# A change to a kernel

A Trainium2 kernel in raw Bass. Each change is traced through the code before it is run; then its result is given, and at the end why.

## The inputs

The reference program's inputs, by name, type and shape:

~~~text
x: float32 [4, 192, 128, 128]
L0_conv_temperature: float32 [4, 1, 1]
L0_conv_qkv_w: float32 [576, 192, 1, 1, 1]
L0_conv_qkv_dw_w: float32 [576, 1, 3, 3, 3]
L0_conv_proj_w: float32 [192, 192, 1, 1, 1]
L0_conv_fc_w: float32 [9, 12, 1, 1, 1]
L0_conv_fc_b: float32 [9]
L0_conv_dep_w: float32 [192, 9, 3, 3, 3]
L0_conv_dep_b: float32 [192]
L0_conv_gate_w1: float32 [96, 192, 1, 1]
L0_conv_gate_b1: float32 [96]
L0_conv_gate_w2: float32 [1, 96, 1, 1]
L0_conv_gate_b2: float32 [1]
L1_conv_Wk: float32 [192, 192]
L1_conv_Wv: float32 [192, 192]
L1_conv_Wr: float32 [192, 192]
L1_conv_Wo: float32 [192, 192]
L1_conv_ln_g: float32 [192]
L1_conv_ln_b: float32 [192]
L1_conv_w_decay: float32 [192]
L1_conv_u: float32 [192]
~~~

## The kernel

This version passes the check below. Parts that the changes do not touch are left out, as marked.

~~~python
# ... lines 1 to 3 stand in the diff
F = mybir.dt.float32
ALU = mybir.AluOpType
ACT = mybir.ActivationFunctionType
AX = mybir.AxisListType
B, C, H, W = 4, 192, 128, 128
HW = H * W
HEADS, CPG = 4, 48
C3 = 3 * C
G3 = 3 * HEADS
GROUPS = 32
CG = C // GROUPS
HALF = C // 2
ROW = C3 * W
PAD_IMG = (H + 2) * ROW
GN_EPS = 1e-5
LN_EPS = 1e-5
def wait(engine, sem, value):
    if isinstance(value, int) and value <= 0:
        return
    engine.wait_ge(sem, value)
def own_wait(engine, passed):
    engine.sem_inc(passed, 1)
class Stage:
    def __init__(self, nc, name):
        self.nc, self.name, self.ctx, self.sems = nc, name, ExitStack(), []
# ... lines 29 to 34 left out
    def sb(self, name, shape):
        return self.ctx.enter_context(self.nc.sbuf_tensor(f"{self.name}_{name}", shape, F))
    def ps(self, name, shape):
        return self.ctx.enter_context(self.nc.psum_tensor(f"{self.name}_{name}", shape, F))
    def sem(self, name):
        self.sems.append(self.nc.alloc_semaphore(f"{self.name}_{name}"))
        return self.sems[-1]
    def block(self):
        return self.ctx.enter_context(self.nc.Block())
# ... lines 44 to 50 left out
def tile_column(sp, dst, src, sem, second=None):
# ... lines 52 to 56 left out
def group_stats(nc, x, stat0):
    LOAD, BN = 4096, 512
    PER = CG * HW
    NL = PER // LOAD
    xg = x.rearrange("b (g c) h w -> (b g) (c h w)", g=GROUPS)
    with Stage(nc, "gs") as st:
# ... lines 63 to 68 left out
        reduced, aggregated, rooted, scaled, stored = map(st.sem, ("reduced", "aggregated", "rooted", "scaled", "stored"))
        block = st.block()
        @block.sync
        def _(sp):
            for n in range(2):
                sp.dma_start(xt[:, n, :], xg[:, n * LOAD:(n + 1) * LOAD]).then_inc(loaded[n], 16)
            with sp.Fori(1, NL // 2) as i:
                for h in range(2):
                    sp.wait_ge(reduced, 2 * i + h - 1)
                    sp.dma_start(xt[:, h, :], xg[:, bass.ds((2 * i + h) * LOAD, LOAD)]).then_inc(loaded[h], 16)
# ... lines 79 to 82 left out
        def _(dve):
            with dve.Fori(0, NL // 2) as i:
                for h in range(2):
                    dve.wait_ge(loaded[h], 16 * i + 16)
                    for k in range(LOAD // BN):
                        last = nc.vector.bn_stats(bn[:, bass.ds((2 * i + h) * (LOAD // BN * 6) + 6 * k, 6)],
                                                  xt[:, h, k * BN:(k + 1) * BN])
                    last.then_inc(reduced, 1)
            dve.wait_ge(reduced, NL)
            nc.vector.bn_aggr(mv[:, :], bn[:, :]).then_inc(aggregated, 1)
            dve.wait_ge(aggregated, 1)
            nc.vector.tensor_scalar(out[:, 1:2], mv[:, 1:2], GN_EPS, None, ALU.add).then_inc(aggregated, 1)
# ... lines 95 to 99 left out
            nc.vector.tensor_copy(wide[:, :, :], out[:, :].rearrange("p (a s) -> p a s", a=1).to_broadcast([128, CG, 2])).then_inc(scaled, 1)
# ... lines 101 to 104 left out
def by_row(ap):
    return ap.rearrange("p (r w) -> p r w", w=W)
def depthwise_consts(nc, ctx):
    return [ctx.enter_context(nc.sbuf_tensor(f"keep_{name}", shape, F))
            for name, shape in (("tw", [128, 6 * C, 3]), ("wv", [128, C // 64, 9]), ("mask", [128, H + 1]))]
def pointwise(nc, x, stat0, w1t, gate_b1, w2t, gate_b2, u, gate_sums, dww, turned_w, consts, d):
    M, NM = 112, 6
    T, SUB = 1024, 512
# ... lines 113 to 116 left out
    with Stage(nc, "pw") as st:
# ... lines 118 to 129 left out
        g0 = st.sb("g0", [128, SUB])
# ... lines 131 to 133 left out
        tw, wv, mask = consts
        zero = st.sb("zero", [128, ROW // 128])
        early, masked = st.sem("early"), st.sem("masked")
        weights, spread, gsum_stored, passed = map(st.sem, ("weights", "spread", "gsum_stored", "passed"))
        loaded = [st.sem(f"loaded{h}") for h in range(2)]
        stored = [st.sem(f"stored{h}") for h in range(2)]
        normed, product, by_act, by_dve = map(st.sem, ("normed", "product", "by_act", "by_dve"))
        NWL = 16 * 14
        P, A, D = 2 * NM + 1, 7, 9
        RT, RS = T // W, SUB // W
# ... lines 144 to 149 left out
        def rows_back(lo, h, e, m, q):
            top = RT - 1 - q * RS
            stop = top - RS
            rows = slice(top, stop if stop >= 0 else None, -1)
            return ut[lo:M, h, e, m, :].rearrange("p (r w) -> p r w", w=W)[:, rows, :]
        block = st.block()
        def load(sp, j, h):
            tile_loads(sp, xt[:, h], xv, h, bass.ds(j * T, T), loaded[h])
        def store(sp, j, h):
# ... lines 159 to 161 left out
            own_wait(sp, passed)
            back = (NJ - 1 - j) * T
            for e in range(2):
                b = 2 * h + e
                sp.dma_start(u[0:FIRST, b, bass.ds(back, T)], ut[HALF:M, h, e, 0, :]).then_inc(stored[h], 16)
                sp.dma_start(u[FIRST:C3, b, bass.ds(back, T)].rearrange("(m p) t -> p m t", p=M),
                             ut[:, h, e, 1:NM, :]).then_inc(stored[h], 16)
        @block.sync
        def _(sp):
            for h in range(2):
                load(sp, 0, h)
# ... lines 173 to 178 left out
            sp.dma_start(b2[:, :], bass.AP(gate_b2.tensor, 0, [[0, 128], [1, 1]])).then_inc(weights, 16)
            for h in range(2):
                sp.sem_inc(stored[h], 1)
            def turn(j, last):
                for h in range(2):
                    if not last:
                        sp.wait_ge(normed, 2 * j + h + 1)
                        own_wait(sp, passed)
                        load(sp, j + 1, h)
                    store(sp, j, h)
# ... lines 189 to 197 left out
        def _(pool):
            pool.wait_ge(weights, NWL)
            nc.gpsimd.memset(zero[:, :], 0.0).then_inc(masked, 1)
            def norm(j):
                for h in range(2):
                    pool.wait_ge(loaded[h], 64 * (j + 1))
                    pool.wait_ge(product, products(2 * j + h - 2, 1, NM))
                    own_wait(pool, passed)
# ... lines 206 to 211 left out
            for p in range(3):
                pool.dma_start(tw[p:128:3, :, :].rearrange("p m i -> p (m i)"),
                               bass.AP(turned_w.tensor, p * 18 * C, [[0, len(range(p, 128, 3))], [1, 18 * C]])).then_inc(early, 16)
# ... lines 215 to 217 left out
            for b in range(B):
                for at in (0, PAD_IMG - ROW):
                    pool.dma_start(d[b, at:at + ROW].rearrange("(p n) -> p n", p=128), zero[:, :]).then_inc(early, 16)
            nc.gpsimd.memset(mask[:, :], 1.0).then_inc(masked, 1)
            for k, (sign, base) in enumerate(((1, 2 - H), (-1, H))):
                pool.wait_ge(masked, k + 2)
                nc.gpsimd.affine_select(out=mask[:, :], in_=mask[:, :], compare_op=ALU.is_ge, fill=0.0, base=base,
                                        pattern=[[sign, H + 1]], channel_multiplier=sign).then_inc(masked, 1)
# ... lines 226 to 230 left out
        def _(pe):
            mm = nc.tensor.matmul
            pe.sem_inc(product, P * 2)
            pe.wait_ge(weights, NWL)
            pe.wait_ge(spread, 1)
            with pe.Fori(0, NJ) as j:
                for h in range(2):
                    n = 2 * j + h
                    pe.wait_ge(normed, n + 1)
                    for q in range(2):
# ... lines 241 to 244 left out
                        for first in range(0, NM, NBANK):
# ... lines 246 to 253 left out
                            for m in range(first, first + NBANK):
# ... lines 255 to 259 left out
                                last.then_inc(product, 1)
# ... lines 261 to 264 left out
                    last.then_inc(product, 1)
        @block.scalar
        def _(act):
            act.sem_inc(by_act, A)
            act.wait_ge(weights, NWL)
            with act.Fori(0, NJ) as j:
                for h in range(2):
                    n = 2 * j + h
                    for q in range(2):
                        act.wait_ge(product, products(n, q, 0))
# ... lines 275 to 279 left out
                        for m in (2, 4):
                            act.wait_ge(product, products(n, q, m))
# ... lines 282 to 284 left out
                    act.wait_ge(product, products(n, 1, NM))
# ... lines 286 to 288 left out
        def _(dve):
            dve.sem_inc(by_dve, D)
            dve.wait_ge(weights, NWL)
            nc.vector.tensor_copy(w2r[:, :], w2[:, :].to_broadcast([HALF, 32])).then_inc(spread, 1)
            with dve.Fori(0, NJ) as j:
                for h in range(2):
                    n = 2 * j + h
                    dve.wait_ge(stored[h], 64 * j + 1)
                    for q in range(2):
                        dve.wait_ge(product, products(n, q, 0))
# ... lines 299 to 301 left out
                        for m in (1, 3, 5):
                            dve.wait_ge(product, products(n, q, m))
# ... lines 304 to 307 left out
                    own_wait(dve, passed)
                    nc.vector.tensor_scalar(g0[:, :], sg[:, :], 0.0, None, ALU.max, ALU.add,
                                            accum_out=gs[:, bass.ds(n, 1)]).then_inc(by_dve, 1)
def depthwise(nc, u, consts, d):
    GC = 8
    CQK = 2 * C
    NG = CQK // GC
    TW = H + 1
    GW = 3 * GC
    VC = 64
    NV = C // VC
    VR = 16
    NR = H // 2 // VR
    S = NV * NR
    assert B * S == NG and NR % 2 == 0
    tw, wv, mask = consts
    uv = u.rearrange("c b (h w) -> h (c b) w", w=W)
    with Stage(nc, "dw") as st:
        it = st.sb("it", [128, 2, GC * B, W + 2])
# ... lines 327 to 331 left out
        built, padded, passed = map(st.sem, ("built", "padded", "passed"))
# ... lines 333 to 336 left out
        product, by_act, tapped = map(st.sem, ("product", "by_act", "tapped"))
        block = st.block()
        def load(sp, n, h):
            for k in range(4):
                sp.dma_start(it[:, h, k * GC:(k + 1) * GC, 1:W + 1],
                             uv[:, bass.ds(n * (GC * B) + k * GC, GC), :]).then_inc(loaded[h], 16)
        def build(engine, n, h):
            rows = bass.ds(n * GW, GW) if not isinstance(n, int) else slice(n * GW, (n + 1) * GW)
# ... lines 345 to 348 left out
        def store(act, n, h):
            act.wait_ge(by_act, GC * (n + 2))
            own_wait(act, passed)
            for b in range(B):
                img = d[b, ROW:ROW + C3 * HW].rearrange("(c h w) -> h c w", h=H, w=W)
                act.dma_start(img[:, bass.ds(n * GC, GC), :], ot[:, h, :, b * W:(b + 1) * W]).then_inc(stored[h], 16)
        def v_loads(k):
            return sum(2 + (r % NR in (0, NR - 1)) for r in k)
        def load_v(sp, b, k):
            g, r = divmod(k, NR)
            c0 = CQK + VC * g
            for half in range(2):
                lo = H // 2 * half + VR * r - 1
                first, last = max(lo, 0), min(lo + VR + 2, H)
                part = slice(VC * half, VC * half + VC)
                src = u[c0:c0 + VC, b, first * W:last * W].rearrange("c (h w) -> c h w", w=W)
                sp.dma_start(vi[part, k % 2, first - lo:last - lo, 1:W + 1], src).then_inc(v_loaded[k % 2], 16)
                if last - first < VR + 2:
                    slot = 0 if lo < 0 else VR + 1
                    sp.dma_start(vi[part, k % 2, slot, 1:W + 1],
                                 d[0, 0:VC * W].rearrange("(p w) -> p w", w=W)).then_inc(v_loaded[k % 2], 16)
        def store_v(sp, b, k):
            g, r = divmod(k, NR)
            c0 = CQK + VC * g
# ... lines 373 to 378 left out
        def _(sp):
# ... lines 380 to 384 left out
            def turns(b, last):
                for k in range(S):
                    n, h = S * b + k, k % 2
                    sp.wait_ge(product, GC * (n + 1))
# ... lines 389 to 391 left out
                    own_wait(sp, passed)
                    if not (last and k >= S - 2):
                        load_v(sp, b if k < S - 2 else b + 1, (k + 2) % S)
                    store_v(sp, b, k)
            with sp.Fori(0, B - 1) as b:
# ... lines 397 to 402 left out
        def _(pool):
            for ten in (it, vi):
                nc.gpsimd.memset(ten[:, :, :, 0:1], 0.0)
                last = nc.gpsimd.memset(ten[:, :, :, W + 1:W + 2], 0.0)
            last.then_inc(padded, 1)
        @block.tensor
        def _(pe):
            with pe.Fori(0, NG // 2) as i:
                for h in range(2):
# ... lines 412 to 414 left out
                    for c in range(GC):
                        pe.wait_ge(by_act, GC * n + c + 1)
                        for dx in range(3):
                            mm = nc.tensor.matmul(po[c][:, :].rearrange("p (b w) -> p b w", b=B),
                                                  tt[:, h, 3 * c + dx, 0:H],
                                                  it[:, h, B * c:B * (c + 1), dx:dx + W],
                                                  start=dx == 0, stop=dx == 2)
                        mm.then_inc(product, 1)
        @block.scalar
        def _(act):
# ... lines 425 to 427 left out
            with act.Fori(0, NG // 2) as i:
                for h in range(2):
                    n = 2 * i + h
                    act.wait_ge(stored[h], 16 * B * i + 1)
                    for c in range(GC):
                        act.wait_ge(product, GC * n + c + 1)
                        nc.scalar.activation(ot[:, h, c, :], po[c][:, :], ACT.Copy).then_inc(by_act, 1)
                    store(act, n, h)
        @block.vector
        def _(dve):
            for h in range(2):
                build(nc.vector, h, h)
            def turns(b, last):
                for k in range(S):
                    g, h, n = k // NR, k % 2, S * b + k
                    dve.wait_ge(v_loaded[h], 16 * (v_loads(range(h, S, 2)) * b + v_loads(range(h, k + 1, 2))))
                    dve.wait_ge(v_stored[h], 32 * (S // 2 * b + k // 2) + 1)
                    for tap in range(9):
                        dy, dx = divmod(tap, 3)
                        top = VR + 1 - dy
                        rows = slice(top, top - VR if top >= VR else None, -1)
                        src, w = vi[:, h, rows, dx:dx + W], wv[:, g, tap:tap + 1]
                        if tap == 0:
                            nc.vector.tensor_scalar(vo[:, h], src, w, None, ALU.mult).then_inc(tapped, 1)
                        else:
                            dve.wait_ge(tapped, 9 * n + tap)
                            nc.vector.scalar_tensor_tensor(vo[:, h], src, w, vo[:, h], ALU.mult, ALU.add).then_inc(tapped, 1)
                    if not (last and k >= S - 2):
                        dve.wait_ge(product, GC * (n + 1))
                        own_wait(dve, passed)
                        build(nc.vector, n + 2, h)
            with dve.Fori(0, B - 1) as b:
                turns(b, False)
            turns(B - 1, True)
def image(d, b):
    return d[b, ROW:ROW + C3 * HW].rearrange("(c t) -> c t", t=HW)
def gram_scores(nc, d, temperature, attn_d):
    QK, NI, E = 2 * CPG, B * HEADS, 24
    NE = QK // E
    with Stage(nc, "gr") as st:
        qk = st.sb("qk", [128, 2, QK, W])
        sq = st.sb("sq", [128, 2, E, W])
# ... lines 470 to 482 left out
        consts, vectors, product, normed, squared, reduced, copied, rooted, scored, small, stored = map(
            st.sem, ("consts", "vectors", "product", "normed", "squared", "reduced", "copied", "rooted", "scored", "small",
                     "stored"))
        block = st.block()
        ND = 8
        @block.sync
        def _(sp):
            sp.dma_start(temp[:, :], bass.AP(temperature.tensor, 0, [[0, CPG], [1, HEADS]])).then_inc(vectors, 16)
            for n in range(NI):
                b, hd = divmod(n, HEADS)
                wait(sp, product, n - 1)
                wait(sp, squared, NE * (n - 1))
                img = image(d, b).rearrange("c (h w) -> h c w", h=H)
                for k in range(2):
                    c0 = k * C + hd * CPG
                    for e in range(0, CPG, 12):
                        sp.dma_start(qk[:, n % 2, k * CPG + e:k * CPG + e + 12, :],
                                     img[:, c0 + e:c0 + e + 12, :]).then_inc(loaded[n % 2], 16)
# ... lines 501 to 504 left out
        def _(pool):
# ... lines 506 to 508 left out
            nc.gpsimd.affine_select(out=ident[:, :], in_=ident[:, :], compare_op=ALU.not_equal, fill=1.0,
                                    base=0, pattern=[[-1, CPG]], channel_multiplier=1).then_inc(consts, 1)
        @block.tensor
        def _(pe):
            pe.wait_ge(consts, 3)
            with pe.Fori(0, B) as b:
                for hd in range(HEADS):
# ... lines 516 to 519 left out
                    for w in range(W):
                        p = 64 * (w % 2)
                        mm = nc.tensor.matmul(pg[h][p:p + CPG, :], qk[:, h, 0:CPG, w], qk[:, h, CPG:QK, w],
                                              start=w < 2, stop=w >= W - 2, skip_group_check=True)
                    mm.then_inc(product, 1)
                    pe.wait_ge(reduced, NE * (HEADS * b + hd + 1))
                    nc.tensor.matmul(pn[h][:, :], ones[:, :], ss[:, h, :], start=True, stop=True).then_inc(normed, 1)
        @block.scalar
        def _(act):
            act.sem_inc(rooted, 2)
            def finish(n):
                h = n % 2
                act.wait_ge(product, n + 1)
                wait(act, scored, n + 1)
                nc.scalar.activation(gb[:, h, :], pg[h][64:64 + CPG, :], ACT.Copy).then_inc(copied, 1)
                act.wait_ge(normed, n + 1)
                nc.scalar.activation(nrm[:, h, :], pn[h][:, :], ACT.Sqrt).then_inc(rooted, 1)
            for n in range(NI):
                h = n % 2
                act.wait_ge(loaded[h], 16 * ND * (n // 2 + 1))
                for e in range(NE):
                    wait(act, reduced, NE * n + e - 1)
# ... lines 542 to 547 left out
        def _(dve):
# ... lines 549 to 551 left out
            def reduce(n):
                for e in range(NE):
                    dve.wait_ge(squared, NE * n + e + 1)
                    wait(dve, normed, n - 1)
                    nc.vector.tensor_reduce(ss[:, n % 2, E * e:E * e + E], sq[:, e % 2, :, :], AX.X, ALU.add).then_inc(reduced, 1)
            def score(n):
                h, hd = n % 2, n % HEADS
                dve.wait_ge(rooted, n + 3)
                nc.vector.tensor_scalar(nrm[:, h, :], nrm[:, h, :], 1e-12, None, ALU.max).then_inc(small, 1)
                dve.wait_ge(product, n + 1)
                nc.vector.tensor_copy(ga[:, :], pg[h][0:CPG, :]).then_inc(small, 1)
                dve.wait_ge(small, 8 * n + 2)
                nc.vector.tensor_tensor(nqd[:, :], nrm[:, h, 0:CPG], ident[:, :], ALU.mult).then_inc(small, 1)
                nc.vector.reciprocal(nrm[:, h, CPG:QK], nrm[:, h, CPG:QK]).then_inc(small, 1)
                dve.wait_ge(small, 8 * n + 4)
                nc.vector.tensor_reduce(nq[:, :], nqd[:, :], AX.X, ALU.add).then_inc(small, 1)
                dve.wait_ge(copied, n + 1)
                nc.vector.tensor_tensor(ga[:, :], ga[:, :], gb[:, h, :], ALU.add).then_inc(small, 1)
                dve.wait_ge(small, 8 * n + 6)
                nc.vector.reciprocal(nq[:, :], nq[:, :]).then_inc(small, 1)
                dve.wait_ge(small, 8 * n + 7)
                nc.vector.scalar_tensor_tensor(a[:, n, :], ga[:, :], nq[:, 0:1], nrm[:, h, CPG:QK], ALU.mult, ALU.mult).then_inc(small, 1)
                dve.wait_ge(small, 8 * n + 8)
                nc.vector.tensor_scalar(a[:, n, :], a[:, n, :], temp[:, hd:hd + 1], None, ALU.mult).then_inc(scored, 1)
            for n in range(NI):
                reduce(n)
                if n:
# ... lines 579 to 587 stand in the diff
    NBANK = 6
    NW = W // S
    RG = B * HEADS * CPG // 128
    RJ = CPG // NB
    with Stage(nc, "bc") as st:
        fcr = st.sb("fcr", [10, G3 + 1])
# ... lines 594 to 599 stand in the diff
        taps = z[0:10, 0, 0:7, :, :].rearrange("p c b w -> p (c b w)")[:, 0:9 * C].rearrange("p (c k) -> p c k", k=9)
        tmp = z[:, 1, 0:6, :, :].rearrange("p c b w -> p (c b w)")[:, 0:C * ROUT].rearrange("p (c j r) -> p c j r", j=JJ, r=ROUT)
        xt = st.sb("xt", [128, 2, CQ, 2 * W])
        a = st.sb("a", [128, RG, CPG])
        tri = st.sb("tri", [128, CPG, CPG])
        gt = st.sb("gt", [128, RG, RJ, CPG])
        eq = st.sb("eq", [128, RG, RJ, CPG])
# ... lines 607 to 641 stand in the diff
            dv = branch_w.rearrange("c o d y x -> o c (d y x)")
            sp.dma_start(taps[0:9, :, :], dv[:, :, 9:18]).then_inc(wl, 16)
            sp.dma_start(taps[9:10, :, 4:5], branch_b.rearrange("(a c k) -> a c k", a=1, k=1),
# ... lines 645 to 651 stand in the diff
            for h in range(2):
                sp.wait_ge(stored[h], 16 * NB)
        @block.gpsimd
        def _(pool):
# ... lines 656 to 706 stand in the diff
            pe.wait_ge(wl, 48)
            for n in range(9):
                wait(pe, rmade, 2 * (n - 1))
                nc.tensor.matmul(pr[n % 2][:, :], fcx[:, :], taps[:, :, n], start=True, stop=True).then_inc(rprod, 1)
            pe.wait_ge(rmade, 19)
            with pe.Fori(0, NB) as i:
                for h in range(2):
                    pe.wait_ge(turned, B * i + 2 * h + 2)
                    for q in range(CQ):
                        pe.wait_ge(added, 2 * CQ * i + CQ * h + q + 1)
                        for dx in range(3):
                            for c4 in range(4):
                                c = 4 * q + c4
                                mm = nc.tensor.matmul(po[q % NBANK][32 * c4:32 * c4 + 32, :, :],
                                                      wc[:, c, dx, :, :].rearrange("p j r -> p (j r)"),
                                                      z[:, h, c, :, dx:dx + W], start=dx == 0, stop=dx == 2,
                                                      skip_group_check=True)
                        mm.then_inc(product, 1)
        @block.vector
        def _(dve):
            dve.wait_ge(wl, 48)
# ... lines 728 to 741 stand in the diff
                dve.wait_ge(rprod, n + 1)
                dve.wait_ge(rmade, 2 * n + 1)
                src = pr[n % 2][:, :].rearrange("p (c j a) -> p c j a", j=JJ, a=1).to_broadcast([128, CPG, JJ, ROUT])
                m = mask[:, dy, :].rearrange("p (a b r) -> p a b r", a=1, b=1).to_broadcast([128, CPG, JJ, ROUT])
                nc.vector.tensor_tensor(tmp, src, m, ALU.mult).then_inc(rmade, 1)
                dve.wait_ge(rmade, 2 * n + 2)
                nc.vector.tensor_tensor(wc[:, :, dx, :, :], wc[:, :, dx, :, :], tmp, ALU.add).then_inc(rmade, 1)
# ... lines 749 to 765 stand in the diff
                ai = a[:, :, :].rearrange("p g (a k) -> p g a k", a=1).to_broadcast([128, RG, RJ, CPG])
                aj = a[:, :, bass.ds(RJ * i, RJ)].rearrange("p g (j a) -> p g j a", a=1).to_broadcast([128, RG, RJ, CPG])
                tj = tri[:, bass.ds(RJ * i, RJ), :].rearrange("p (a j) k -> p a j k", a=1).to_broadcast([128, RG, RJ, CPG])
                dve.wait_ge(cmp, n)
                own_wait(dve, passed)
                nc.vector.tensor_tensor(gt[:, :, :, :], ai, aj, ALU.is_gt).then_inc(cmp, 1)
                nc.vector.tensor_tensor(eq[:, :, :, :], ai, aj, ALU.is_equal).then_inc(cmp, 1)
                dve.wait_ge(cmp, n + 2)
                own_wait(dve, passed)
                nc.vector.tensor_tensor(eq[:, :, :, :], eq[:, :, :, :], tj, ALU.mult).then_inc(cmp, 1)
                dve.wait_ge(cmp, n + 3)
                nc.vector.tensor_tensor(gt[:, :, :, :], gt[:, :, :, :], eq[:, :, :, :], ALU.add).then_inc(cmp, 1)
                dve.wait_ge(cmp, n + 4)
# ... lines 779 to 802 stand in the diff
    NS = gate_sums.shape[1]
    with Stage(nc, "aw") as st:
        a = st.sb("a", [CPG, NI, CPG])
        e = st.sb("e", [CPG, NI, CPG])
        rank = st.sb("rank", [CPG, NI, CPG])
        mx = st.sb("mx", [CPG, NI])
        sm = st.sb("sm", [CPG, NI])
        gsum = st.sb("gsum", [1, NS])
        g1 = st.sb("g1", [1, 1])
        ones = st.sb("ones", [1, CPG])
        kk = st.sb("kk", [CPG, 1])
        pj = st.sb("pj", [CPG, HEADS, C])
        ptt = st.sb("ptt", [CPG, NI, C])
        pk = st.ps("pk", [CPG, 1])
        po = [st.ps(f"p{k}", [CPG, C]) for k in range(2)]
        loaded, step, kb, product, copied, expd, stored = map(
            st.sem, ("loaded", "step", "kb", "product", "copied", "expd", "stored"))
        block = st.block()
        @block.sync
        def _(sp):
            sp.dma_start(a[:, :, :], attn_d.rearrange("(n c) k -> c n k", c=CPG)).then_inc(loaded, 16)
            sp.dma_start(rank[:, :, :], rank_d.rearrange("(n c) k -> c n k", c=CPG)).then_inc(loaded, 16)
            sp.dma_start(gsum[:, :], gate_sums).then_inc(loaded, 16)
            sp.dma_start(pj[:, :, :], projt.rearrange("(h c) o -> c h o", h=HEADS)).then_inc(loaded, 16)
            for b in range(B):
                sp.wait_ge(copied, HEADS * (b + 1))
# ... lines 829 to 831 left out
        def _(dve):
            nc.vector.memset(ones[:, :], 1.0)
            dve.wait_ge(loaded, 64)
            nc.vector.tensor_reduce(g1[:, :], gsum[:, :], AX.X, ALU.add).then_inc(step, 1)
            nc.vector.tensor_reduce(mx[:, :], a[:, :, :], AX.X, ALU.max).then_inc(step, 1)
            dve.wait_ge(step, 2)
            nc.vector.tensor_tensor(a[:, :, :], a[:, :, :], mx[:, :].rearrange("p (n a) -> p n a", a=1).to_broadcast([CPG, NI, CPG]),
                                    ALU.subtract).then_inc(step, 1)
            dve.wait_ge(kb, 1)
            nc.vector.tensor_scalar(kk[:, :], pk[:, :], float(CPG) / (B * HW), -1.0, ALU.mult, ALU.add).then_inc(step, 1)
# ... lines 842 to 847 left out
            nc.vector.tensor_reduce(sm[:, :], e[:, :, :], AX.X, ALU.add).then_inc(step, 1)
# ... lines 849 to 851 left out
            nc.vector.tensor_tensor(e[:, :, :], e[:, :, :], sm[:, :].rearrange("p (n a) -> p n a", a=1).to_broadcast([CPG, NI, CPG]),
                                    ALU.mult).then_inc(step, 1)
            for n in range(NI):
                dve.wait_ge(product, n + 1)
                nc.vector.tensor_copy(ptt[:, n, :], po[n % 2][:, :]).then_inc(copied, 1)
# ... lines 857 to 862 left out
        def _(pe):
# ... lines 864 to 866 left out
            for n in range(NI):
                wait(pe, copied, n - 1)
                nc.tensor.matmul(po[n % 2][:, :], e[:, n, :], pj[:, n % HEADS, :], start=True, stop=True).then_inc(product, 1)
def apply_attention(nc, x, d, t, pt_d, x1, stat1):
    T, SUB = 1024, 512
# ... lines 872 to 874 left out
    with Stage(nc, "ap") as st:
# ... lines 876 to 887 left out
        weights, passed = st.sem("weights"), st.sem("passed")
# ... lines 889 to 892 left out
        product, added, consts, step, avg, rooted, s_stored, counted = map(
            st.sem, ("product", "added", "consts", "step", "avg", "rooted", "s_stored", "counted"))
        block = st.block()
        xv = x.rearrange("b (m p) h w -> b p m (h w)", m=2)
        tv = t.rearrange("j g (p r) (q b w) -> b (j g) q p r w", r=8, b=2, w=W)
        x1v = x1.rearrange("b (m p) t -> b p m t", m=2)
        def load(sp, j, b):
            v = image(d, b)[2 * C:3 * C, bass.ds(j * T, T)].rearrange("(k p) t -> p k t", k=2)
            sp.dma_start(vt[:, b % 2, :, :], v).then_inc(loaded[b % 2], 16)
            sp.dma_start(xt[:, b % 2, :, :], xv[b, :, :, bass.ds(j * T, T)]).then_inc(loaded[b % 2], 16)
        def load_t(act, j, b):
            for q in range(C // 16):
                m, p = divmod(16 * q, HALF)
                src = tv[b % 2, bass.ds(2 * j + b // 2, 1), q].rearrange("a p r w -> (a p) r w")
                act.dma_start(tt[p:p + 16, b % 2, m, :].rearrange("p (r w) -> p r w", w=W), src).then_inc(t_loaded[b % 2], 16)
        @block.sync
        def _(sp):
# ... lines 910 to 913 left out
            load(sp, 0, 0)
            load(sp, 0, 1)
            def turn(j, last):
                for b in range(B):
                    if not (last and b >= 2):
                        sp.wait_ge(added, 4 * (4 * j + b + 2))
                        own_wait(sp, passed)
                        load(sp, j if b < 2 else j + 1, (b + 2) % B)
                    sp.wait_ge(added, 4 * (4 * j + b + 2))
                    own_wait(sp, passed)
                    sp.dma_start(x1v[b, :, :, bass.ds(j * T, T)], xo[:, b % 2, :, :]).then_inc(stored[b % 2], 16)
            with sp.Fori(0, NJ - 1) as j:
                turn(j, False)
            turn(NJ - 1, True)
# ... lines 928 to 934 left out
        def _(pe):
            pe.wait_ge(weights, 16 * B)
            with pe.Fori(0, NJ) as j:
                for b in range(B):
                    n = 4 * j + b
                    pe.wait_ge(loaded[b % 2], 32 * (2 * j + b // 2 + 1))
                    for q in range(2):
                        for m in range(2):
# ... lines 943 to 946 left out
                            mm.then_inc(product, 1)
# ... lines 948 to 952 left out
        def _(pool):
            nc.gpsimd.memset(grp[:, :, :], 1.0 / CG).then_inc(consts, 1)
            pool.wait_ge(consts, 1)
            nc.gpsimd.affine_select(out=grp[:, :, :], in_=grp[:, :, :], compare_op=ALU.is_ge, fill=0.0, base=0,
                                    pattern=[[-CG, HALF // CG], [0, CG]], channel_multiplier=1).then_inc(consts, 1)
            pool.wait_ge(consts, 2)
            nc.gpsimd.affine_select(out=grp[:, :, :], in_=grp[:, :, :], compare_op=ALU.is_ge, fill=0.0, base=CG - 1,
                                    pattern=[[CG, HALF // CG], [0, CG]], channel_multiplier=-1).then_inc(consts, 2)
        @block.vector
        def _(dve):
            dve.sem_inc(added, 4)
            dve.sem_inc(joined, 4)
            with dve.Fori(0, NJ) as j:
                for b in range(B):
# ... lines 967 to 970 left out
                    for q in range(2):
                        for m in range(2):
                            cols = slice(q * SUB, (q + 1) * SUB)
                            dve.wait_ge(product, 4 * n + 2 * q + m + 1)
                            nc.vector.tensor_tensor(xo[:, b % 2, m, cols], po[2 * q + m][:, :], tt[:, b % 2, m, cols],
                                                    ALU.add).then_inc(joined, 1)
                    for q in range(2):
                        for m in range(2):
                            cols = slice(q * SUB, (q + 1) * SUB)
                            dve.wait_ge(joined, 4 * n + 2 * q + m + 5)
                            nc.vector.tensor_tensor(xo[:, b % 2, m, cols], xo[:, b % 2, m, cols], xt[:, b % 2, m, cols],
                                                    ALU.add).then_inc(added, 1)
                    dve.wait_ge(added, 4 * (n + 2))
                    for q in range(2):
                        for m in range(2):
                            last = nc.vector.bn_stats(bn[:, 2 * b + m, bass.ds(12 * j + 6 * q, 6)],
# ... lines 987 to 996 left out
            nc.vector.tensor_tensor(sq[:, :, 1], sq[:, :, 1], mv[:, :, 1], ALU.add).then_inc(step, 1)
# ... lines 998 to 1003 left out
            nc.vector.scalar_tensor_tensor(sq[:, :, 1], mv[:, :, 1], GN_EPS, sq[:, :, 0], ALU.add, ALU.subtract).then_inc(avg, 1)
# ... lines 1005 to 1009 left out
        def _(act):
            load_t(act, 0, 0)
            load_t(act, 0, 1)
            def turn(j, last):
                for b in range(B):
                    if not (last and b >= 2):
                        act.wait_ge(joined, 4 * (4 * j + b + 2))
                        own_wait(act, passed)
                        load_t(act, j if b < 2 else j + 1, (b + 2) % B)
# ... lines 1019 to 1034 left out
def load_weight(sp, w, wt, sem):
    for at in (WA, WB):
        sp.dma_start(w[:, at:at + LO], wt[0:LO, 0:LO]).then_inc(sem, 16)
    for p in (0, 64):
        sp.dma_start(w[p:p + 64, WX:WX + LO], wt[LO:C, 0:LO]).then_inc(sem, 16)
    for at in (WC, WE):
        sp.dma_start(w[:, at:at + 64], wt[0:LO, LO:C]).then_inc(sem, 16)
# ... lines 1042 to 1052 left out
def scale_weight(nc, w, column, sem):
    for lo, hi, tile in W_PARTS:
        nc.vector.tensor_scalar(w[:, lo:hi], w[:, lo:hi], column[:, tile, 0:1], None, ALU.mult).then_inc(sem, 1)
# ... lines 1056 to 1069 left out
def row(ap):
    return ap.rearrange("p a b t -> p (a b t)")
def spread_decay(nc, dve, ewt, ew, slot, spread):
    for tile in range(3):
        last = nc.vector.tensor_copy(ewt[:, tile].rearrange("p b t -> p (b t)"), ew[:, tile, :].to_broadcast([128, 2 * CH + 2]))
    last.then_inc(spread, 1)
    dve.wait_ge(spread, 1)
    nc.vector.memset(ewt[:, :, :, slot:slot + 1], 0.0).then_inc(spread, 1)
    dve.wait_ge(spread, 2)
# ... lines 1079 to 1086 left out
def wkv_backward(nc, pair, x1, stat1, wkt, wvt, decay, bonus, bb_d, y_d, mx_d):
    with Stage(nc, f"wb{pair}") as st:
# ... lines 1089 to 1110 left out
        cleared, vectors, weights, scaled, biased, consts, expd, spread, passed = map(
            st.sem, ("cleared", "vectors", "weights", "scaled", "biased", "consts", "expd", "spread", "passed"))
        NV = 16 * 12
# ... lines 1114 to 1120 left out
        block = st.block()
# ... lines 1122 to 1124 left out
        def _(sp):
# ... lines 1126 to 1131 left out
            def step(n, h, t):
                if has(n):
                    wait(sp, v_done, n - 1)
                    own_wait(sp, passed)
# ... lines 1136 to 1263 left out
def wkv_forward(nc, pair, x1, stat1, wrt, wot, decay, bonus, ln_g, ln_b, bb_d, y_d, mx_d, out):
    with Stage(nc, f"wf{pair}") as st:
# ... lines 1266 to 1268 left out
        one = st.sb("one", [128, LO])
# ... lines 1270 to 1305 left out
        cleared, ones_made, vectors, weights, scaled, consts, expd, folded, means, spread, passed = map(
# ... lines 1307 to 1317 left out
        NV = 16 * (4 * 5 + 1)
        block = st.block()
# ... lines 1320 to 1463 left out
        def _(pool):
# ... lines 1465 to 1470 left out
            nc.gpsimd.affine_select(out=ident[:, :], in_=ident[:, :], compare_op=ALU.not_equal, fill=1.0,
                                    base=0, pattern=[[-1, 128]], channel_multiplier=1).then_inc(ones_made, 1)
# ... lines 1473 to 1562 left out
        consts = depthwise_consts(nc, kept)
# ... lines 1564 to 1617 left out
~~~

## The check

Each version is built for the chip and then run in the instruction-level simulator with its race detector on. The run must end, and the outputs must be finite and agree with the reference within bounds. A version can fail by a data race, a semaphore race, a deadlock, NaN or inf, wrong values, a read of memory that it has not written, or a refusal by the build. The simulator fills memory that was never written with NaN and refuses most reads of bytes that still belong to an earlier tile.

## Change 1, to the kernel above

~~~diff
--- before.py
+++ after.py
@@ -1,3 +1,4 @@
+import itertools
 import concourse.bass as bass
 from concourse import mybir
 from contextlib import ExitStack
@@ -579,9 +580,12 @@
                     score(n - 1)
             score(NI - 1)
 def branch_conv(nc, d, fcb, branch_w, branch_b, attn_d, rank_d, t):
-    RIN, ROUT = 10, 8
-    Q, S = 30, 32
-    FLAG, TOP, LOW = Q, Q + 1, S + Q
+    ROUT = 8
+    S = 32
+    HALO, OLD = 2 * S, 3 * S
+    NE = 2 * G3
+    NCONST = 24
+    FLAG, TOP, LOW = OLD + NE, OLD + NE + 1, OLD + NE + 2
     NB = H // ROUT
     JJ = C // CPG
     CQ = CPG // 4
@@ -594,6 +598,7 @@
         ext = st.sb("ext", [10, 4, G3])
         fcx = st.sb("fcx", [10, 128])
         mask = st.sb("mask", [128, 3, ROUT])
+        late = st.sb("late", [128, 3, ROUT])
         wc = st.sb("wc", [128, CPG, 3, JJ, ROUT])
         xp = st.sb("xp", [128, 2, NW, S, CPG])
         z = st.sb("z", [128, 2, CPG, 2, W + 2])
@@ -607,35 +612,39 @@
         rank = st.sb("rank", [128, RG, CPG])
         pr = [st.ps(f"r{k}", [128, C]) for k in range(2)]
         po = [st.ps(f"p{k}", [128, 2, W]) for k in range(NBANK)]
-        wl, consts, spread, rprod, rmade, flagged, tied, al, cmp, rank_stored = map(
-            st.sem, ("wl", "consts", "spread", "rprod", "rmade", "flagged", "tied", "al", "cmp", "rank_stored"))
+        wl, consts, spread, rprod, rmade, flagged, al, cmp, rank_stored = map(
+            st.sem, ("wl", "consts", "spread", "rprod", "rmade", "flagged", "al", "cmp", "rank_stored"))
         p_loaded = [st.sem(f"p_loaded{h}") for h in range(2)]
+        e_loaded = [st.sem(f"e_loaded{h}") for h in range(2)]
         u_loaded = [st.sem(f"u_loaded{h}") for h in range(2)]
         stored = [st.sem(f"stored{h}") for h in range(2)]
-        product, added, turned, passed = map(st.sem, ("product", "added", "turned", "passed"))
+        product, added, turned, copied, passed = map(st.sem, ("product", "added", "turned", "copied", "passed"))
         block = st.block()
-        NL = 6
-        def load(queue, i, b, quads):
-            for quad in quads:
-                    for part in range(3):
-                        lo = Q * quad
-                        r = lo // G3 + part
-                        first, last = max(lo, r * G3), min(lo + Q, (r + 1) * G3)
-                        row = d[b, bass.ds((ROUT * i + r) * ROW, ROW)].rearrange("(k w n) -> w k n", k=NW, w=S)
-                        c0 = (first - r * G3) * CPG
-                        queue.dma_start(xp[S * quad:S * quad + S, b % 2, :, first - lo:last - lo, :].rearrange("p k s c -> p k (s c)"),
-                                     row[:, :, c0:c0 + (last - first) * CPG]).then_inc((p_loaded if quads[0] == 0 else u_loaded)[b % 2], 16)
-        def loads(queue, quads):
-            for h in range(2):
-                load(queue, 0, h, quads)
-            for b in range(2):
-                queue.wait_ge(turned, b + 1)
-                load(queue, 0, b + 2, quads)
-            with queue.Fori(0, NB - 1) as i:
+        NL = 5
+        SP_PIECES = ((0, 0, 2, 0, G3), (1, 0, 4, 8, 4), (0, G3, 3, 0, G3), (1, 4, 5, 0, G3), (0, 2 * G3, 4, 0, 8))
+        POOL_PIECES = ((2, 0, 8, 0, G3), (1, 4 + G3, 6, 0, G3), (2, G3, 9, 0, G3), (1, 4 + 2 * G3, 7, 0, 4), (2, 2 * G3, 7, 4, 8))
+        EDGE_PIECES = ((3, 0, 0, 0, G3), (3, G3, 1, 0, G3))
+        def load(queue, i, b, pieces, sem):
+            for quad, slot, r, g0, n in pieces:
+                row = d[b, bass.ds((ROUT * i + r) * ROW, ROW)].rearrange("(k w n) -> w k n", k=NW, w=S)
+                queue.dma_start(xp[S * quad:S * quad + S, b % 2, :, slot:slot + n, :].rearrange("p k s c -> p k (s c)"),
+                                row[:, :, g0 * CPG:(g0 + n) * CPG]).then_inc(sem[b % 2], 16)
+        def loads(queue, pieces, sem, edge, each=None):
+            def block(i, at_edge):
                 for b in range(B):
-                    queue.wait_ge(turned, B * i + b + 3)
-                    own_wait(queue, passed)
-                    load(queue, i + 1, b, quads)
+                    if not (isinstance(i, int) and i == 0 and b < 2):
+                        queue.wait_ge(turned, B * i + b - 1)
+                        own_wait(queue, passed)
+                    load(queue, i, b, pieces, sem)
+                    if edge and at_edge:
+                        load(queue, i, b, EDGE_PIECES, e_loaded)
+                if each:
+                    each(i)
+            block(0, True)
+            block(1, True)
+            with queue.Fori(2, NB - 1) as i:
+                block(i, False)
+            block(NB - 1, True)
         @block.sync
         def _(sp):
             sp.wait_ge(consts, 2)
@@ -645,7 +654,7 @@
                          allow_slow_non_contiguous=True).then_inc(wl, 16)
             sp.dma_start(fcr[0:9, :], fcb).then_inc(wl, 16)
             sp.dma_start(a[:, :, :], attn_d.rearrange("(g p) k -> p g k", p=128)).then_inc(al, 16)
-            loads(sp, (0, 1))
+            loads(sp, SP_PIECES, p_loaded, True)
             sp.wait_ge(cmp, 5 * NB + 1)
             sp.dma_start(rank_d.rearrange("(g p) k -> p g k", p=128), rank[:, :, :]).then_inc(rank_stored, 16)
             sp.wait_ge(rank_stored, 16)
@@ -656,51 +665,61 @@
             nc.gpsimd.memset(taps, 0.0).then_inc(consts, 1)
             nc.gpsimd.memset(fcr[:, 0:G3], 0.0)
             nc.gpsimd.memset(fcr[:, G3:G3 + 1], 1.0).then_inc(consts, 1)
-            nc.gpsimd.memset(mask[:, :, :], 1.0)
-            nc.gpsimd.memset(tri[:, :, :], 1.0).then_inc(tied, 1)
-            nc.gpsimd.memset(xp[:, :, :, Q:S, :], 0.0).then_inc(consts, 1)
-            pool.wait_ge(consts, 3)
-            nc.gpsimd.memset(xp[0:S, :, :, Q:Q + 1, :], 1.0).then_inc(consts, 1)
-            pool.wait_ge(consts, 4)
-            nc.gpsimd.memset(xp[S:2 * S, :, :, Q:Q + 1, :], 1.0).then_inc(consts, 1)
-            pool.wait_ge(consts, 5)
-            pool.wait_ge(tied, 1)
-            nc.gpsimd.affine_select(out=tri[:, :, :], in_=tri[:, :, :], compare_op=ALU.is_gt, fill=0.0, base=0,
-                                    pattern=[[1, CPG], [-1, CPG]], channel_multiplier=0).then_inc(tied, 1)
-            for q in range(4):
-                part = mask[S * q:S * q + S, :, :]
-                nc.gpsimd.affine_select(out=part, in_=part, compare_op=ALU.is_ge, fill=0.0, base=Q * q,
-                                        pattern=[[-G3, 3], [-G3, ROUT]], channel_multiplier=1).then_inc(consts, 1)
-                pool.wait_ge(consts, 6 + 3 * q)
-                nc.gpsimd.affine_select(out=part, in_=part, compare_op=ALU.is_ge, fill=0.0, base=G3 - 1 - Q * q,
-                                        pattern=[[G3, 3], [G3, ROUT]], channel_multiplier=-1).then_inc(consts, 1)
-                pool.wait_ge(consts, 7 + 3 * q)
-                nc.gpsimd.affine_select(out=part, in_=part, compare_op=ALU.is_ge, fill=0.0, base=Q - 1,
-                                        pattern=[[0, 3], [0, ROUT]], channel_multiplier=-1).then_inc(consts, 1)
-                pool.wait_ge(consts, 8 + 3 * q)
-            nc.gpsimd.affine_select(out=mask[:, :, :], in_=mask[:, :, :], compare_op=ALU.not_equal, fill=1.0, base=-FLAG,
-                                    pattern=[[0, 3], [0, ROUT]], channel_multiplier=1).then_inc(consts, 1)
-            pool.wait_ge(consts, 18)
-            for n, (row, dy, rout, fill) in enumerate(((FLAG, 0, 0, 0.0), (FLAG, 2, ROUT - 1, 0.0),
-                                                       (TOP, 0, 0, 1.0), (LOW, 2, ROUT - 1, 1.0))):
-                nc.gpsimd.affine_select(out=mask[:, :, :], in_=mask[:, :, :], compare_op=ALU.not_equal, fill=fill,
-                                        base=-row - 1000 * dy - 10000 * rout,
-                                        pattern=[[1000, 3], [10000, ROUT]], channel_multiplier=1).then_inc(consts, 1)
-                pool.wait_ge(consts, 19 + n)
-            loads(pool, (2, 3))
+            count = itertools.count(3)
+            def made(op):
+                op.then_inc(consts, 1)
+                pool.wait_ge(consts, next(count))
+            def where(part, op, base, steps, channel, fill=0.0):
+                made(nc.gpsimd.affine_select(out=part, in_=part, compare_op=op, fill=fill, base=base,
+                                             pattern=[[steps[0], 3], [steps[1], ROUT]], channel_multiplier=channel))
+            def rows(part, base):
+                where(part, ALU.is_ge, base, (-G3, -G3), 1)
+                where(part, ALU.is_ge, G3 - 1 - base, (G3, G3), -1)
+            made(nc.gpsimd.memset(mask[:, :, :], 1.0))
+            made(nc.gpsimd.memset(late[:, :, :], 1.0))
+            made(nc.gpsimd.memset(xp[OLD:128, :, :, NE:S, :], 0.0))
+            made(nc.gpsimd.memset(xp[OLD:128, :, :, NE:NE + 1, :], 1.0))
+            made(nc.gpsimd.memset(xp[OLD:128, :, :, NE + 2:NE + 3, :], 1.0))
+            made(nc.gpsimd.memset(tri[:, :, :], 1.0))
+            made(nc.gpsimd.affine_select(out=tri[:, :, :], in_=tri[:, :, :], compare_op=ALU.is_gt, fill=0.0, base=0,
+                                         pattern=[[1, CPG], [-1, CPG]], channel_multiplier=0))
+            rows(mask[0:HALO, :, :], NE)
+            rows(mask[HALO:OLD, :, :], 4 * NE)
+            rows(mask[OLD:128, :, :], 0)
+            rows(late[HALO:OLD, :, :], HALO)
+            where(mask[HALO:OLD, :, :], ALU.is_ge, NE - 1, (0, 0), -1)
+            where(late[HALO:OLD, :, :], ALU.is_ge, -NE, (0, 0), 1)
+            where(mask[OLD:128, :, :], ALU.is_ge, NE - 1, (0, 0), -1)
+            made(nc.gpsimd.tensor_tensor(mask[HALO:OLD, :, :], mask[HALO:OLD, :, :], late[HALO:OLD, :, :], ALU.add))
+            where(mask[:, :, :], ALU.not_equal, -FLAG, (0, 0), 1, 1.0)
+            for row, dy, rout, fill in ((FLAG, 0, 0, 0.0), (FLAG, 2, ROUT - 1, 0.0), (TOP, 0, 0, 1.0), (LOW, 2, ROUT - 1, 1.0)):
+                where(mask[:, :, :], ALU.not_equal, -row - 1000 * dy - 10000 * rout, (1000, 10000), 1, fill)
+            loads(pool, POOL_PIECES, u_loaded, False)
         @block.scalar
         def _(act):
             act.sem_inc(added, NBANK)
-            with act.Fori(0, NB) as i:
+            def keep(h, c0):
+                for b in range(2):
+                    last = nc.scalar.activation(z[OLD:OLD + NE, h, c0:c0 + CPG // 2, b, 1:1 + W],
+                                                z[HALO:HALO + NE, h, c0:c0 + CPG // 2, b, 1:1 + W], ACT.Copy)
+                last.then_inc(copied, 1)
+            def evacuate(i, keeps):
                 for h in range(2):
                     wait(act, stored[h], 16 * i)
                     for q in range(CQ):
                         act.wait_ge(product, 2 * CQ * i + CQ * h + q + 1)
                         nc.scalar.activation(xt[:, h, q, :], po[q % NBANK][:, :, :].rearrange("p b w -> p (b w)"),
                                              ACT.Copy).then_inc(added, 1)
+                        if keeps and q % (CQ // 2) == CQ // 2 - 1:
+                            keep(h, 4 * (q + 1) - CPG // 2)
                     act.wait_ge(added, NBANK + 2 * CQ * i + CQ * (h + 1))
                     act.dma_start(t[bass.ds(i, 1), h].rearrange("a p n -> (a p) n"),
                                   xt[:, h, :, :].rearrange("p q n -> p (q n)")).then_inc(stored[h], 16)
+            evacuate(0, False)
+            with act.Fori(1, NB - 2) as i:
+                evacuate(i, True)
+            evacuate(NB - 2, False)
+            evacuate(NB - 1, False)
         @block.tensor
         def _(pe):
             pe.wait_ge(spread, 6)
@@ -728,14 +747,12 @@
             nc.vector.memset(fcx[:, :], 0.0).then_inc(spread, 1)
             nc.vector.tensor_copy(ext[:, :, :], fcr[:, 0:G3].rearrange("p (a g) -> p a g", a=1).to_broadcast([10, 4, G3])).then_inc(spread, 1)
             dve.wait_ge(spread, 2)
-            for q in range(4):
-                at = Q * q % G3
-                last = nc.vector.tensor_copy(fcx[:, S * q:S * q + Q], ext[:, :, :].rearrange("p a g -> p (a g)")[:, at:at + Q])
+            groups = ext[:, :, :].rearrange("p a g -> p (a g)")
+            for p, at, n in ((0, 0, 36), (36, 0, HALO - 36), (HALO, 0, NE), (HALO + NE, 4, S - NE), (OLD, 0, NE)):
+                last = nc.vector.tensor_copy(fcx[:, p:p + n], groups[:, at:at + n])
             last.then_inc(spread, 1)
-            for p, n in ((FLAG, 2), (LOW, 1)):
-                last = nc.vector.tensor_copy(fcx[:, p:p + n], fcr[:, G3:G3 + 1].to_broadcast([10, n]))
-            last.then_inc(spread, 3)
-            dve.wait_ge(consts, 22)
+            nc.vector.tensor_copy(fcx[:, FLAG:FLAG + 3], fcr[:, G3:G3 + 1].to_broadcast([10, 3])).then_inc(spread, 3)
+            dve.wait_ge(consts, 2 + NCONST)
             nc.vector.memset(wc[:, :, :, :, :], 0.0).then_inc(rmade, 1)
             for n in range(9):
                 dy, dx = divmod(n, 3)
@@ -749,17 +766,22 @@
             dve.wait_ge(rmade, 19)
             nc.vector.memset(z[:, :, :, :, 0:1], 0.0)
             nc.vector.memset(z[:, :, :, :, W + 1:W + 2], 0.0)
-            def turn(i, h):
+            def turn(i, h, edge):
+                rows = slice(0, 128 if edge else OLD)
                 for b in (2 * h, 2 * h + 1):
                     dve.wait_ge(p_loaded[b % 2], 16 * NL * (2 * i + b // 2 + 1))
                     dve.wait_ge(u_loaded[b % 2], 16 * NL * (2 * i + b // 2 + 1))
+                    if edge:
+                        dve.wait_ge(e_loaded[b % 2], 32 * (2 * min(i, 2) + b // 2 + 1))
+                    else:
+                        dve.wait_ge(copied, 4 * i + 2 * h - 6)
                     for k in range(NW):
-                        last = nc.vector.transpose(z[:, h, :, b % 2, 1 + S * k:1 + S * k + S],
-                                                   xp[:, b % 2, k, :, :].rearrange("p s c -> p c s"))
+                        last = nc.vector.transpose(z[rows, h, :, b % 2, 1 + S * k:1 + S * k + S],
+                                                   xp[rows, b % 2, k, :, :].rearrange("p s c -> p c s"))
                     last.then_inc(turned, 1)
-            def flags(rows, value):
+            def flags(flag, value):
                 for k in range(2):
-                    last = nc.vector.memset(xp[rows, k, :, Q + 1 if rows.start == 0 else Q:S if rows.start == 0 else Q + 1, :], value)
+                    last = nc.vector.memset(xp[OLD:128, k, :, flag - OLD:flag - OLD + 1, :], value)
                 return last
             def order(i):
                 n = 5 * i + 1
@@ -779,24 +801,24 @@
                 own_wait(dve, passed)
                 nc.vector.tensor_reduce(rank[:, :, bass.ds(RJ * i, RJ)], gt[:, :, :, :], AX.X, ALU.add).then_inc(cmp, 1)
             dve.sem_inc(cmp, 1)
-            dve.wait_ge(tied, 2)
             dve.wait_ge(al, 16)
-            turn(0, 0)
-            turn(0, 1)
+            turn(0, 0, True)
+            turn(0, 1, True)
             dve.wait_ge(turned, B)
-            flags(slice(0, S), 1.0).then_inc(flagged, 1)
+            flags(TOP, 1.0).then_inc(flagged, 1)
             dve.wait_ge(flagged, 1)
-            def body(i):
+            def body(i, edge):
                 for h in range(2):
                     dve.wait_ge(product, 2 * CQ * i + CQ * (h + 1))
-                    turn(i + 1, h)
+                    turn(i + 1, h, edge)
                 order(i)
-            with dve.Fori(0, NB - 2) as i:
-                body(i)
-            dve.wait_ge(turned, B * (NB - 1))
-            flags(slice(S, 2 * S), 0.0).then_inc(flagged, 1)
+            body(0, True)
+            dve.wait_ge(turned, 2 * B)
+            flags(LOW, 0.0).then_inc(flagged, 1)
+            with dve.Fori(1, NB - 2) as i:
+                body(i, False)
             dve.wait_ge(flagged, 2)
-            body(NB - 2)
+            body(NB - 2, True)
             order(NB - 1)
 def attention_weights(nc, attn_d, rank_d, gate_sums, projt, pt_d):
     NI = B * HEADS
~~~

### Trace

1. Diff in order.
- `itertools` is imported.
- Constants: Q and RIN go; HALO=64, OLD=96, NE=24, NCONST=24, FLAG=120, TOP=121, LOW=122.
- New SBUF tile `late`, 96 bytes per partition.
- Semaphore `tied` goes; `e_loaded[2]` and `copied` come.
- NL is 5. `load`/`loads` are rewritten into pieces, over `xp` slots, with edge pieces for quad 3.
- Pool: constants for `mask`, `late`, `xp`, `tri`, all on `consts`.
- Scalar: `keep` copies `z[64:88]` to `z[96:120]`; the loop is split.
- Vector: `fcx` fill, `turn`, `flags` and the body order change.

2. Do the pieces cover each (row, group) pair once? Pair number is 12·row+group.
- Quad 0: slots 0-11 row 2, 12-23 row 3, 24-31 row 4 groups 0-7, so pairs 24..55.
- Quad 1: 0-3 row 4 groups 8-11, 4-15 row 5, 16-27 row 6, 28-31 row 7 groups 0-3, so pairs 56..87.
- Quad 2: 0-11 row 8, 12-23 row 9, 24-31 row 7 groups 4-11, so pairs 96..119 and 88..95.
- Quad 3: rows 0 and 1, pairs 0..23.
All 120 appear once, and every slot of quads 0-2 is written before a transpose reads it.

3. Does `fcx` give each partition its group? Partition 0 is pair 24, 24%12=0; `(36, 0, 28)` starts at pair 60, remainder 0; partition 64 is pair 96, remainder 0; partition 88 is pair 88, remainder 4, with n=8; partition 96 is pair 0. Columns reach 36 of 48. The copies cover 0..119, and `fcx[:, FLAG:FLAG + 3]` covers 120..122. `spread` is 1+1+1+3=6, which PE awaits. Partitions 123..127 stay 0 from the memset.

4. Are the masks right? In `where`, p is local to the part, as in the old `base=Q * q`.
- `mask[0:64]` with base 24 is pair 24+p.
- `mask[64:96]` with base 96, then 23-p>=0, keeps p<24.
- `late[64:96]` with base 64, then p-24>=0, gives pairs 88..95.
- The `tensor_tensor` add merges disjoint supports; both operands are SBUF, so legal on the Pool engine.
- Quad 3 has base 0, kept for p<24.
FLAG then gets all ones, loses (0,0) and (2,7), and TOP and LOW gain one entry each. With steps 1000 and 10000, no other (p, dy, rout) reaches 0. Values agree with the old scheme.

5. Count of `consts`. Two increments come first. `made` calls: mask, late, three on `xp`, two on `tri` =7; four `rows` ×2 =8; three `where` =18; the add 19; FLAG 20; four corners 24. The total is 26, equal to `dve.wait_ge(consts, 2 + NCONST)`, and `count` starts at 3, so each wait asks for its own increment. The removed `tied` wait protected `tri`; that select is now the seventh `made`, inside the 26. `late` and all masks are complete before `wc` is built.

6. Can Sync's early edge loads collide with Pool's `xp` memsets? Sync passes `consts`>=2 and writes quad 3 slots 0..23; the memsets write slots 24..31 (`NE:S`). The bytes are disjoint. Vector's flag memsets touch slots 25 and 26 only, disjoint from all loads.

7. Load waits. Load (i,b) replaces slot b%2, last read by turn (i,b-2), whose `turned` value is 4i+b-1. The code waits `B * i + b - 1`: (0,2) asks 1, (1,0) asks 3, (2,0) asks 7, (15,3) asks 62. At (1,0), turn (0,2) makes 3. Right. Five DMAs per queue per load match NL=5: turn (0,0) waits 80, (0,2) 160, (15,2) 16·5·32=2560. Each later load on a semaphore is issued only after the earlier full count was consumed, so partial increments cannot mix.

8. Edge waits. Edge loads occur for i=0,1,15. `32 * (2 * min(i, 2) + b // 2 + 1)` gives 32, 64, 96, 128, 160, 192, and each `e_loaded[b%2]` gets six steps of 32. Turns with edge: 0, 1 and, by `body(NB - 2, True)`, 15. `min` sees only Python ints.

9. Does `copied` match? `keep` runs in blocks 1..13, twice per h (q=5 and q=11), so block k and h end at 4(k-1)+2(h+1). Turn i waits 4i+2h-6: turn (2,0) wants 2, (2,1) wants 4, (8,0) 26, (14,1) 52. Each is the exact end of the matching half of block i-1. The increment is on the second batch's copy; the first precedes it on the same engine, whose queue the Trainium skill (PSUM) describes as strict FIFO.

10. Can `keep` overwrite rows still being multiplied? At q=5, c0=4·6-24=0 and it writes channels 0..23; `product` for q=5 was awaited and PE issues in order, so matmuls on channels 0..23 are finished. At q=11, c0=24. Its source, quad 2 of the current block, is replaced by Vector only after `copied`. PE's next read follows `turned`, which Vector raises after `copied`. Ordered on every side.

11. Is the content right? Rows 8,9 of block i are rows 0,1 of block i+1. Block 1 loads them by edge, 2..14 copy them, 15 loads them. Border columns 0 and W+1 of `z[96:120]` stay zero because the copy writes `1:1+W`.

12. Flags. Turn 0 sees FLAG=1, TOP=0, LOW=1. After `turned`>=4 TOP becomes 1; turn 1 transposes quad 3 for both h, so `z` holds 1,1,1 through block 14 while `slice(0, OLD)` leaves partitions 120..122 alone. LOW becomes 0 after `turned`>=8, past the last quad 3 read before turn 15; `flagged`>=2 precedes turn 15.

13. Might this deadlock? Vector's turn (i+1,0) needs Scalar to finish block i, h=0, whose products need only turns already done. Turn (i+1,1) needs h=1 likewise. Scalar waits only on product, `added` and its own stores. In `loads`, Sync and Pool wait on earlier turns only. No cycle. At the split, `evacuate(0)` skips the zero `stored` wait; block 14 waits 16·14, which stores 0..13 supply.

14. Legality. Copies read partitions 64..87 and write 96..119, quadrant starts with 24 partitions. Transposes use 96 or 128 partitions in 32×32 blocks. The inner function named `block` shadows only inside `loads`; decorators keep the outer one.

15. Space per partition: fcr 52, ext 192, fcx 512, mask 96, late 96, wc 18432, xp 49152, z 99840, xt 24576, a 1152, tri 9216, gt 3456, eq 3456, rank 1152; total 211380. The Trainium skill (SBUF) gives about 208 KiB usable, so about 1,400 bytes remain. Retained depthwise constants (about 14 KiB) could not have fitted beside this stage before either; the lines of their release are left out.

16. Weighing: no fault was found. The riskiest new access is Scalar's write into `z[96:120]` between PE reads and Vector's turns; `dve.wait_ge(copied, 4 * i + 2 * h - 6)` with the per-q `product` wait closes it. The thin space margin and the unseen constant release are the remaining doubt. The forecast is a pass.

Verdict before the run: it passes the check (chance of passing: 88 in 100).

### Result

The version passed the check. It also gave the right result on a Trainium2 chip.

## Why change 1 passed

A near version failed with a data race:

~~~text
RaceCondition: Serialization hazard (Pool instruction with Q7 core 6 writing SBUF partitions 96-111 then Pool instruction with Q7 core 0 writing SBUF partitions 96-111): the earlier instruction is Pool instruction #131 and engine Pool is only synchronized with Pool instructions through #125 when the current instruction issues; two Q7 cores both reading, or both writing, the same 16 SBUF partitions at the same time can corrupt data and hang the Pool engine (seen on trn2 hardware). Make the Pool engine wait for the earlier instruction's completion before it issues the current one.
Earlier instruction:
[cut]
~~~

From that version to this one (the hunks that bear on the fault; 2 others are left out):

~~~diff
--- before.py
+++ after.py
@@ -585,4 +585,5 @@
     HALO, OLD = 2 * S, 3 * S
     NE = 2 * G3
+    NCONST = 24
     FLAG, TOP, LOW = OLD + NE, OLD + NE + 1, OLD + NE + 2
     NB = H // ROUT
@@ -665,44 +666,33 @@
             nc.gpsimd.memset(fcr[:, 0:G3], 0.0)
             nc.gpsimd.memset(fcr[:, G3:G3 + 1], 1.0).then_inc(consts, 1)
-            nc.gpsimd.memset(mask[:, :, :], 1.0)
-            nc.gpsimd.memset(tri[:, :, :], 1.0).then_inc(tied, 1)
-            nc.gpsimd.memset(late[:, :, :], 1.0)
-            nc.gpsimd.memset(xp[OLD:128, :, :, NE:S, :], 0.0).then_inc(consts, 1)
-            pool.wait_ge(consts, 3)
-            nc.gpsimd.memset(xp[OLD:128, :, :, NE:NE + 1, :], 1.0)
-            nc.gpsimd.memset(xp[OLD:128, :, :, NE + 2:NE + 3, :], 1.0).then_inc(consts, 1)
-            pool.wait_ge(consts, 4)
-            pool.wait_ge(tied, 1)
-            nc.gpsimd.affine_select(out=tri[:, :, :], in_=tri[:, :, :], compare_op=ALU.is_gt, fill=0.0, base=0,
-                                    pattern=[[1, CPG], [-1, CPG]], channel_multiplier=0).then_inc(tied, 1)
+            count = itertools.count(3)
+            def made(op):
+                op.then_inc(consts, 1)
+                pool.wait_ge(consts, next(count))
+            def where(part, op, base, steps, channel, fill=0.0):
+                made(nc.gpsimd.affine_select(out=part, in_=part, compare_op=op, fill=fill, base=base,
+                                             pattern=[[steps[0], 3], [steps[1], ROUT]], channel_multiplier=channel))
             def rows(part, base):
-                nc.gpsimd.affine_select(out=part, in_=part, compare_op=ALU.is_ge, fill=0.0, base=base,
-                                        pattern=[[-G3, 3], [-G3, ROUT]], channel_multiplier=1).then_inc(consts, 1)
-                pool.wait_ge(consts, next(count))
-                nc.gpsimd.affine_select(out=part, in_=part, compare_op=ALU.is_ge, fill=0.0, base=G3 - 1 - base,
-                                        pattern=[[G3, 3], [G3, ROUT]], channel_multiplier=-1).then_inc(consts, 1)
-                pool.wait_ge(consts, next(count))
-            count = itertools.count(5)
+                where(part, ALU.is_ge, base, (-G3, -G3), 1)
+                where(part, ALU.is_ge, G3 - 1 - base, (G3, G3), -1)
+            made(nc.gpsimd.memset(mask[:, :, :], 1.0))
+            made(nc.gpsimd.memset(late[:, :, :], 1.0))
+            made(nc.gpsimd.memset(xp[OLD:128, :, :, NE:S, :], 0.0))
+            made(nc.gpsimd.memset(xp[OLD:128, :, :, NE:NE + 1, :], 1.0))
+            made(nc.gpsimd.memset(xp[OLD:128, :, :, NE + 2:NE + 3, :], 1.0))
+            made(nc.gpsimd.memset(tri[:, :, :], 1.0))
+            made(nc.gpsimd.affine_select(out=tri[:, :, :], in_=tri[:, :, :], compare_op=ALU.is_gt, fill=0.0, base=0,
+                                         pattern=[[1, CPG], [-1, CPG]], channel_multiplier=0))
             rows(mask[0:HALO, :, :], NE)
             rows(mask[HALO:OLD, :, :], 4 * NE)
             rows(mask[OLD:128, :, :], 0)
             rows(late[HALO:OLD, :, :], HALO)
-            nc.gpsimd.affine_select(out=mask[HALO:OLD, :, :], in_=mask[HALO:OLD, :, :], compare_op=ALU.is_ge, fill=0.0,
-                                    base=NE - 1, pattern=[[0, 3], [0, ROUT]], channel_multiplier=-1)
-            nc.gpsimd.affine_select(out=late[HALO:OLD, :, :], in_=late[HALO:OLD, :, :], compare_op=ALU.is_ge, fill=0.0,
-                                    base=-NE, pattern=[[0, 3], [0, ROUT]], channel_multiplier=1)
-            nc.gpsimd.affine_select(out=mask[OLD:128, :, :], in_=mask[OLD:128, :, :], compare_op=ALU.is_ge, fill=0.0,
-                                    base=NE - 1, pattern=[[0, 3], [0, ROUT]], channel_multiplier=-1).then_inc(consts, 1)
-            pool.wait_ge(consts, next(count))
-            nc.gpsimd.tensor_tensor(mask[HALO:OLD, :, :], mask[HALO:OLD, :, :], late[HALO:OLD, :, :], ALU.add)
-            nc.gpsimd.affine_select(out=mask[:, :, :], in_=mask[:, :, :], compare_op=ALU.not_equal, fill=1.0, base=-FLAG,
-                                    pattern=[[0, 3], [0, ROUT]], channel_multiplier=1).then_inc(consts, 1)
-            pool.wait_ge(consts, next(count))
-            for n, (row, dy, rout, fill) in enumerate(((FLAG, 0, 0, 0.0), (FLAG, 2, ROUT - 1, 0.0),
-                                                       (TOP, 0, 0, 1.0), (LOW, 2, ROUT - 1, 1.0))):
-                nc.gpsimd.affine_select(out=mask[:, :, :], in_=mask[:, :, :], compare_op=ALU.not_equal, fill=fill,
-                                        base=-row - 1000 * dy - 10000 * rout,
-                                        pattern=[[1000, 3], [10000, ROUT]], channel_multiplier=1).then_inc(consts, 1)
-                pool.wait_ge(consts, next(count))
+            where(mask[HALO:OLD, :, :], ALU.is_ge, NE - 1, (0, 0), -1)
+            where(late[HALO:OLD, :, :], ALU.is_ge, -NE, (0, 0), 1)
+            where(mask[OLD:128, :, :], ALU.is_ge, NE - 1, (0, 0), -1)
+            made(nc.gpsimd.tensor_tensor(mask[HALO:OLD, :, :], mask[HALO:OLD, :, :], late[HALO:OLD, :, :], ALU.add))
+            where(mask[:, :, :], ALU.not_equal, -FLAG, (0, 0), 1, 1.0)
+            for row, dy, rout, fill in ((FLAG, 0, 0, 0.0), (FLAG, 2, ROUT - 1, 0.0), (TOP, 0, 0, 1.0), (LOW, 2, ROUT - 1, 1.0)):
+                where(mask[:, :, :], ALU.not_equal, -row - 1000 * dy - 10000 * rout, (1000, 10000), 1, fill)
             loads(pool, POOL_PIECES, u_loaded, False)
         @block.scalar
@@ -763,5 +753,5 @@
             last.then_inc(spread, 1)
             nc.vector.tensor_copy(fcx[:, FLAG:FLAG + 3], fcr[:, G3:G3 + 1].to_broadcast([10, 3])).then_inc(spread, 3)
-            dve.wait_ge(consts, 18)
+            dve.wait_ge(consts, 2 + NCONST)
             nc.vector.memset(wc[:, :, :, :, :], 0.0).then_inc(rmade, 1)
             for n in range(9):
~~~

The easiest place to break was the Pool constant setup, which now mixes operands starting at partitions 0, 64 and 96. By the settled rule, the Q7 cores are counted from the operand's start. Partitions 96-111 therefore belong to core 6 in `memset(late[:, :, :], 1.0)`, but to core 0 in `memset(xp[OLD:128, :, :, NE:S, :], 0.0)`. The Trainium skill (GPSIMD) says consecutive Pool instructions are no barrier between cores. The message supplies the checked rule: two cores both writing the same 16 partitions need a completion wait, even where the bytes differ.

The near version issued the full-height memsets of `mask`, `tri` and `late`, then that `xp` memset, with no wait between. Its message names core 6 then core 0 on 96-111. In the printed lines only these full-height memsets followed by that `xp` memset form such a pair with no wait between, so Pool instruction #131 is one of the three.

Here `made` attaches an increment to each instruction and immediately runs `pool.wait_ge(consts, next(count))`. With two earlier increments and `itertools.count(3)`, the k-th of these waits asks for k + 2 and is met only by the k-th setup instruction. The waits run from 3 to 26, and `2 + NCONST` matches. This also orders the start-64 `tensor_tensor` before the full `mask` select, which the near version left unwaited. The old kernel's `xp[:, :, :, Q:S, :]` memset started at 0, so it used the same core map as its neighbours.

The trace in hindsight. The forecast was right. Step 5 decided it: 7+8+3+1+1+4=24 calls, total 26, each wait asking "for its own increment". It used this only to show that constants are complete. No step asked which Q7 core writes which partitions, and step 16 ranked Scalar's copy as riskiest, so the near version's hazard was closed by the right line without its reason. Recounted and confirmed: `turned` 62, load count 2560, `copied` 2, 4, 26 and 52, `e_loaded` 192, and 211380 bytes with about 1,400 spare. Step 15 rested on left-out lines for the release of the depthwise constants; the pass settles that the kernel fits. Step 9's reliance on FIFO for the first, unincremented copy drew no complaint, and the chip result was right.

To carry over. When Pool setup instructions change their start partition, map each operand's 16-partition blocks to cores counted from its start, and check for a completion wait or an explicit drain between any two instructions, consecutive or not, in which different cores both read or both write one block.
